# A change to a kernel

A Trainium2 kernel in raw Bass. Each change is traced through the code before it is run; then its result is given, and at the end why.

## The inputs

From the reference program:

~~~python
kernel_name = 'mk_macaron_d2_jaxref_r8_5faf2a'
~~~

The reference program's inputs, by name, type and shape:

~~~text
L0_attn_x: float32 [4, 512, 128]
L0_attn_W_DQ: float32 [128, 32]
L0_attn_W_UQ: float32 [32, 128]
L0_attn_W_QR: float32 [32, 64]
L0_attn_W_DKV: float32 [128, 32]
L0_attn_W_UK: float32 [32, 128]
L0_attn_W_UV: float32 [32, 128]
L0_attn_W_KR: float32 [128, 4]
L0_attn_W_O: float32 [128, 128]
L0_ffn_router_w: float32 [128, 8]
L0_ffn_expert_bias: float32 [8]
L0_ffn_w1: float32 [8, 128, 128]
L0_ffn_w2: float32 [8, 128, 128]
L0_ffn_w3: float32 [8, 128, 128]
L0_ffn_sw1: float32 [128, 128]
L0_ffn_sw2: float32 [128, 128]
L0_ffn_sw3: float32 [128, 128]
L1_attn_gate_W: float32 [1152, 128]
L1_attn_value_W: float32 [128, 128]
L1_attn_gamma: float32 [128]
L1_attn_beta: float32 [128]
L1_ffn_W_in: float32 [2040, 128]
L1_ffn_b_in: float32 [2040]
L1_ffn_W_out: float32 [128, 2040]
~~~

## The kernel

This version passes the check below. Parts that the changes do not touch are left out, as marked.

~~~python
from contextlib import ExitStack
import numpy as np
import concourse.bass as bass
from concourse import mybir
F32 = mybir.dt.float32
F32R = mybir.dt.float32r
BF16 = mybir.dt.bfloat16
ALU = mybir.AluOpType
ACT = mybir.ActivationFunctionType
AX = mybir.AxisListType
P = 128
NB = 4
L = 512
TT = L // P
NE = 8
NX = NE + 1
NH = 16
NPAIR = NH // 2
DL = 32
DH, DR = 8, 4
# ... lines 21 to 26 left out
QK_SCALE = float(1.0 / np.sqrt(np.float32(DH + DR)))
P_LOW = float(np.exp(-80.0 * QK_SCALE))
P_HIGH = float(np.exp(80.0 * QK_SCALE))
N_PHASES = 6
PHASES = ("moe0", "attn", "moe1", "tree0", "mix", "tree1")
# ... lines 32 to 35 left out
def shape_constants():
    ident = np.eye(P, dtype=np.float32)
    sel = np.zeros((P, NE, P), np.float32)
# ... lines 39 to 41 left out
    before = np.broadcast_to(np.tril(np.ones((NE, NE), np.float32), -1).reshape(1, -1), (P, NE * NE))
    path = np.zeros((P, P), np.float32)
    limit = np.zeros((P, 2), np.float32)
    row = {n: r for r, n in enumerate(inner_order())}
    for i in range(P):
        m, weight, rights = 127 + i, 1.0, 0.0
        while m > 0:
            parent = (m - 1) // 2
            right = m == 2 * parent + 2
            path[row[parent], i] = -weight if right else weight
            rights += weight if right else 0.0
            m = parent
            if row[m] == i:
                weight = 8.0
        limit[i] = 7.5 - rights, 0.5 - rights
    inv = np.float32(10000.0) ** (-np.arange(0, DR, 2, dtype=np.float32) / np.float32(DR))
    ang = np.arange(L, dtype=np.float32)[:, None] * inv.astype(np.float32)
    cos = np.repeat(np.cos(ang).astype(np.float32), 2, axis=1).T
# ... lines 60 to 71 stand in the diff
    out = {}
    out["x"] = g["L0_attn_x"]
    up = np.zeros((P, NX, 2, P), f)
    down = np.zeros((P, NX, P), f)
    up[:, 0, 0], up[:, 0, 1], down[:, 0] = g["L0_ffn_sw1"], g["L0_ffn_sw3"], g["L0_ffn_sw2"]
    up[:, 1:, 0] = g["L0_ffn_w1"].transpose(1, 0, 2)
    up[:, 1:, 1] = g["L0_ffn_w3"].transpose(1, 0, 2)
    down[:, 1:] = g["L0_ffn_w2"].transpose(1, 0, 2)
    out["up"], out["down"] = up.reshape(P, -1), down.reshape(P, -1)
    router = np.zeros((P, P), f)
    router[:, :NE] = g["L0_ffn_router_w"]
    out["router"] = router
    out["ebias"] = np.tile(g["L0_ffn_expert_bias"][None, :], (P, 1))
# ... lines 85 to 88 left out
    aw = np.zeros((P, 9, P), f)
    aw[:DL, 0], aw[:DL, 4] = g["L0_attn_W_DQ"].T, g["L0_attn_W_DKV"].T
    aw[:DL, 1], aw[:DL, 5], aw[:DL, 6] = uq, uk, g["L0_attn_W_UV"]
    for c, dims in enumerate(([0, 1, 2, 3], swap)):
        aw[:DL, 2 + c, :P // 2] = qr[:, :, dims].transpose(0, 2, 1).reshape(DL, P // 2)
        aw[:, 7 + c, P // 2:] = np.repeat(g["L0_attn_W_KR"][:, dims], NH, axis=1)
# ... lines 95 to 99 left out
    tin = np.zeros((P, TREES, 2, P), f)
    tout = np.zeros((P, TREES, 2, P), f)
    tb = np.zeros((P, TREES, 2), f)
# ... lines 103 to 108 left out
    mw = np.zeros((P, 10, P), f)
# ... lines 110 to 112 left out
    out["gb"] = np.tile(np.concatenate([g["L1_attn_gamma"], g["L1_attn_beta"]])[None, :], (P, 1))
    for name, a in shape_constants():
        out[name] = a
    return {k: np.ascontiguousarray(v) for k, v in out.items()}
def macaron(nc, d, out, n_phases=6):
    with ExitStack() as ctx:
        def sb(name, shape, dt=F32):
            return ctx.enter_context(nc.sbuf_tensor(name, shape, dt))
        def sem(name):
            return ctx.enter_context(nc.semaphore(name))
        X = sb("X", [P, NB * TT, P])
        xhi = sb("xhi", [P, NB * L], F32R)
        xlo = sb("xlo", [P, NB * L], F32R)
        xn = sb("xn", [P, TT, P])
        stats = sb("stats", [P, TT, 6])
        mv = sb("mv", [P, TT, 2])
        veps = sb("veps", [P, TT])
        rstd = sb("rstd", [P, TT])
        mhalf = sb("mhalf", [P, TT])
        yT = sb("yT", [P, L])
        UP_A, UP_B = slice(0, 4 * P), slice(4 * P, NX * 2 * P)
        ident = sb("ident_s", [P, P])
        before = sb("before_s", [P, NE, NE])
# ... lines 136 to 142 stand in the diff
        down = sb("down_s", [P, NX, P])
        wo = sb("wo_s", [P, P])
        up_hi = sb("up_hi", [P, NX * 2, P], F32R)
        up_lo = sb("up_lo", [P, NX * 2, P], F32R)
        raw_r = sb("raw_r", [P, P])
        router_hi = sb("router_hi", [P, P], F32R)
        router_lo = sb("router_lo", [P, P], F32R)
        sel = sb("sel_s", [P, NE, P], F32R)
        attw_hi = sb("attw_hi", [P, 5, P], F32R)
        attw_lo = sb("attw_lo", [P, 5, P], F32R)
        tin = sb("tin_s", [P, 2, NCH * P], F32R)
        tin_hi, tin_lo = (tin[:, i, :].rearrange("p (a b) -> p a b", a=NCH) for i in range(2))
        path = sb("path_s", [P, P], BF16)
# ... lines 156 to 161 left out
        pb = work[:].rearrange("p (a w) -> p a w", a=4)
        def rows(at, n):
            return work[:, at * L:(at + n) * L].rearrange("p (a l) -> p a l", a=n)
# ... lines 165 to 182 left out
        QS = sb("QS", [P, NPAIR, L], F32R)
        KS = sb("KS", [P, NPAIR, L], F32R)
        avT = sb("avT", [P, L])
        rden = sb("rden", [P, TT, 4])
        att = sb("att", [P, TT, NH, DH])
        attT = yT
# ... lines 189 to 194 left out
        bank = ctx.enter_context(nc.psum_tensor("bank", [P, 8, L], F32))
# ... lines 196 to 206 left out
        s_late = sem("late_consts_loaded")
        s_out = sem("out_stored")
        x_new = sem("x_new")
        ln_stat, ln_agg, ln_eps, ln_rstd, ln_xn = (sem("ln_" + k) for k in ("stat", "agg", "eps", "rstd", "xn"))
        xn_ps, x_hi_ready, x_lo_ready = sem("xn_transposed"), sem("x_hi_ready"), sem("x_lo_ready")
        y_sb, y_ps = sem("y_in_sbuf"), sem("y_token_major")
        w_hi = {k: sem(k + "_hi_ready") for k in ("up", "attw")}
        w_ready = {k: sem(k + "_split") for k in ("up", "router", "sel", "attw", "tin", "mixw", "path", "tout")}
        setup_v, setup_p = sem("vector_setup"), sem("pool_setup")
        S = {}
        for ph in PHASES:
            kind = ph[:-1] if ph[-1].isdigit() else ph
            names = {
# ... lines 220 to 226 stand in the diff
            }[kind]
            S[ph] = {n: sem(f"{ph}_{n}") for n in names}
        def phases():
            for p, name in enumerate(PHASES[:n_phases]):
                yield p, name
        def wait_apart(eng, s, value):
            eng.wait_ge(s, value)
            eng.nop(nofuse=True)
        def over_batches(p, body):
            more = p < n_phases - 1
            for b in range(NB):
                body(b, b == NB - 1, b == 0 or more)
        def summed(p, b):
# ... lines 240 to 252 left out
        def _(sp):
            def load_x(b):
                sp.dma_start(X[:, TT * b:TT * (b + 1), :], d["x"][b].rearrange("(c p) d -> p c d", p=P)).then_inc(s_x[b], 16)
            load_x(0)
            sp.dma_start(ident[:], d["ident"]).then_inc(s_const, 16)
            sp.dma_start(raw_r[:], d["router"]).then_inc(s_moe, 16)
            sp.dma_start(raw[:, UP_A], d["up"][:, UP_A]).then_inc(s_up[0], 16)
            load_x(1)
            sp.dma_start(before[:].rearrange("p a b -> p (a b)"), d["before"]).then_inc(s_moe, 16)
            sp.dma_start(ebias[:], d["ebias"]).then_inc(s_moe, 16)
            sp.dma_start(sel_raw, d["sel"]).then_inc(s_moe, 16)
            sp.dma_start(raw[:, UP_B], d["up"][:, UP_B]).then_inc(s_up[1], 16)
            sp.dma_start(down[:].rearrange("p a b -> p (a b)"), d["down"]).then_inc(s_down, 16)
            load_x(2)
# ... lines 267 to 273 stand in the diff
            sp.dma_start(attw_raw, d["attw"]).then_inc(s_raw["attw"], 16)
            def rows_out(b):
                for tiles, rows, done in (((q_hi, q_lo), q_rows, "q_lo"), ((k_hi, k_lo), k_rows, "k_lo")):
                    sp.wait_ge(S["attn"][done], b + 1)
                    for x in range(2):
                        sp.dma_start(rows[b % 2, x, 0:DH].rearrange("d h l -> (d h) l"), tiles[x].bitcast(F32)).then_inc(s_rows, 16)
                sp.wait_ge(S["attn"]["rot_lo"], b + 1)
                for x, tile in enumerate((r_hi, r_lo[:])):
                    for half, rows in enumerate((q_rows, k_rows)):
                        sp.dma_start(rows[b % 2, x, DH:DH + DR].rearrange("d h l -> (d h) l"),
                                     tile[64 * half:64 * half + 64, :].bitcast(F32)).then_inc(s_rows, 16)
            def slots_in(b, half):
                sp.wait_ge(s_rows, 128 * (b + 1))
                if b:
                    sp.wait_ge(S["attn"]["scores"], 2 * (NPAIR * (b - 1) + 4 * half + 4))
                s4, n = slice(4 * half, 4 * half + 4), DH + DR
                for j in range(2):
                    q, k = (rows[b % 2].rearrange("x d (j s) l -> j (x d) s l", j=2)[j][:, s4, :] for rows in (q_rows, k_rows))
                    r = 64 * j
                    for dst, src in ((QS[r:r + 2 * n, s4, :], q), (QS[r + 2 * n:r + 3 * n, s4, :], q[0:n]),
                                     (KS[r:r + n, s4, :], k[0:n]), (KS[r + n:r + 3 * n, s4, :], k)):
                        sp.dma_start(dst.bitcast(F32), src).then_inc(s_slots[half], 16)
# ... lines 296 to 312 left out
        def _(pool):
            def rstd_of(n):
                pool.wait_ge(ln_eps, n + 1)
                nc.gpsimd.tensor_tensor(rstd[:], veps[:], mhalf[:], ALU.pow).then_inc(ln_rstd, 1)
# ... lines 317 to 321 left out
            rstd_of(0)
            rstd_of(1)
# ... lines 324 to 327 left out
            rstd_of(2)
# ... lines 329 to 333 left out
            def rotated(b):
                s = S["attn"]
                pool.wait_ge(s["rope_cos"], b + 1)
                pool.wait_ge(s["rope_sin"], b + 1)
                nc.gpsimd.tensor_tensor(lgT[:], ck_x[:], lgT[:], ALU.add).then_inc(s["rot"], 1)
                pool.wait_ge(s["rot_hi"], b + 1)
                pool.wait_ge(s_rows, 128 * b)
                nc.gpsimd.tensor_tensor(r_lo[:], lgT[:], r_hi.bitcast(F32), ALU.subtract).then_inc(s["rot_lo"], 1)
            for p, ph in phases():
                s = S[ph]
                if ph == "moe0":
                    rstd_of(NB * (p + 1) - 1)
                    pool.wait_ge(s_late, 128)
                    nc.gpsimd.tensor_copy(path[:], path_raw).then_inc(w_ready["path"], 1)
                    if p < n_phases - 1:
                        for b in range(1, NB):
# ... lines 350 to 360 stand in the diff
                        if b == 0:
                            return
                        pool.wait_ge(S["mix"]["l_eps"], b)
                        nc.gpsimd.tensor_tensor(rstd[:], veps[:], mhalf[:], ALU.pow).then_inc(S["mix"]["l_rstd"], 1)
                    def body(b, last, renorm):
                        pool.wait_ge(s["v_wrap"], b + 1)
                        for i, g in enumerate((2, 5, 8)):
                            if i == 1:
                                mixture_rstd(b)
                            pool.wait_ge(s["gate"], 9 * b + g + 1)
                            pool.wait_ge(s["summed"], at_least(6 * b + 2 * i - 4))
                            sh = PADV + SHIFTS[g]
                            nc.gpsimd.tensor_tensor(prod_p[:, i, :], act_s[:, g % 3, :], vpad[:, sh:sh + L], ALU.mult).then_inc(s["prod_p"], 1)
                        if renorm:
                            rstd_of(NB * (p + 1) + b - 1)
                    over_batches(p, body)
                else:
                    if ph.startswith("tree"):
                        def body(b, last, renorm):
                            for t in range(TREES):
                                if t == 1 and after_mix(p, b):
                                    mixture_rstd(NB)
                                if t == (1 if b == 0 and not after_mix(p, b) else 3):
                                    if renorm:
                                        rstd_of(NB * (p + 1) + b - 1)
                                for i in (2 * t, 2 * t + 1):
                                    pool.wait_ge(s["h_hi"], NCH * b + i + 1)
                                    pool.wait_ge(s["outp"], at_least(NCH * b + i - 3))
                                    nc.gpsimd.tensor_tensor(node_lo[i % 4], h_s[:, i % 4, :], node_hi[i % 4].bitcast(F32),
                                                            ALU.subtract).then_inc(s["h_lo"], 1)
                        over_batches(p, body)
                        continue
                    rstd_of(NB * (p + 1) - 1)
                    if ph == "moe1":
# ... lines 395 to 398 left out
                        if p < n_phases - 1:
                            rstd_of(NB * (p + 1))
                        pool.wait_ge(s_raw["mixw"], 16)
                        split_weights("mixw", mix_hi[:], mix_lo[:], raw[:, 0:10 * P].rearrange("p (a b) -> p a b", a=10))
                        if p < n_phases - 1:
                            for b in range(2, NB):
                                rstd_of(NB * (p + 1) + b - 1)
        @block.scalar
        def _(act):
# ... lines 408 to 452 left out
            for p, ph in phases():
                s = S[ph]
                n0 = NB * (p + 1)
                if ph.startswith("moe"):
                    ahead = p + 1 == A and p < n_phases - 1
                    def body(b, last, renorm):
                        first = b == 0
                        tail_copy(p, b)
                        for i in range(NX):
                            act.wait_ge(s["gate_ps"], NX * b + i + 1)
                            act.wait_ge(s["h"], NX * b + max(i - 1, 0))
                            nc.scalar.activation(act_s[:, i % 2, :], bank[:, i % 2, :], ACT.Silu).then_inc(s["silu"], 1)
                            if first and i == 0:
                                if p == 0:
                                    weights_T(s, 0)
                                    up_high(1, UP_B)
                            if first and i in (1, 3) and p == 0:
                                x_high((i + 1) // 2, (i + 1) // 2)
                            if i == 5 and renorm:
                                x_high(n0 + b - 1, before_of(b))
                            if not last:
                                if i == 2:
                                    router_logits(s, b + 1)
                                if i == 4:
                                    router_exp(s, b + 1)
                                if i == 8:
                                    weights_T(s, b + 1)
                                if ahead and b == NB - 2 and i in (5, 7):
                                    attw_high((i - 5) // 2)
                            elif ahead:
                                if i == 1:
                                    queries_high(0, psR)
                                if i == 2:
                                    keys_high(0, psR)
                                if i == 5:
                                    rot_high(0)
# ... lines 489 to 493 left out
                    over_batches(p, body)
                elif ph == "attn":
                    def av_copy(i):
                        act.wait_ge(s["av"], i + 1)
                        act.wait_ge(s["avt_ps"], i)
                        copy(avT[:], bank[:, psR, :]).then_inc(s["avT"], 1)
                    def att_copy(b):
                        act.wait_ge(s["att_ps"], b + 1)
                        copy(attT[:], bank[:, psH, :]).then_inc(s["attT"], 1)
                    def exp(b, pr, part):
                        act.wait_ge(s["av"], at_least(4 * b + pr // 2 - 1))
                        act.wait_ge(s["scores"], 2 * (NPAIR * b + pr) + part + 1)
                        banks = slice(0, 2) if part == 0 else slice(2, 5)
                        nc.scalar.activation(pb[:, pr % 4, banks.start * L:banks.stop * L], bank[:, banks, :].rearrange("p a l -> p (a l)"),
                                             ACT.Exp, scale=QK_SCALE).then_inc(s["exp"], 1)
                    def body(b, last, renorm):
                        first = b == 0
                        for pr in range(NPAIR):
                            exp(b, pr, 0)
                            if pr == 3 and not first:
                                att_copy(b - 1)
                            exp(b, pr, 1)
                            if pr == 0 and not last:
                                queries_high(b + 1)
                            if pr == 1 and not last:
                                keys_high(b + 1)
                            if pr == 4 and not last:
                                rot_high(b + 1)
                            if last and p < n_phases - 1:
                                if pr == 2:
                                    router_logits(S["moe1"], 0, psH)
                                if pr == 3:
                                    router_exp(S["moe1"], 0)
                                if pr == 7:
                                    weights_T(S["moe1"], 0, psH)
                            if pr == 7 and renorm:
                                x_high(n0 + b - 1, before_of(b), psH)
                            if pr == 1:
                                act.wait_ge(s["v_ps"], b + 1)
                                act.wait_ge(s["av"], 4 * b)
                                copy(v_aug[:, :, :, 0:DH], bank[:, psH, :].rearrange("p (t h e) -> p t h e", t=TT, h=NH)).then_inc(s["v_sb"], 1)
                            if pr % 2 == 1 and not (first and pr == 1):
                                av_copy(4 * b + (pr - 1) // 2 - 1)
# ... lines 537 to 539 left out
                    over_batches(p, body)
                    av_copy(4 * NB - 1)
                    att_copy(NB - 1)
                elif ph.startswith("tree"):
                    def body(b, last, renorm):
                        first = b == 0
                        if first:
                            tail_copy(p, b)
                        for i in range(NCH):
                            act.wait_ge(s["logit_ps"], NCH * b + i + 1)
                            act.wait_ge(s["mask"], at_least(NCH * b + i - 3))
                            nc.scalar.activation(act_s[:, i % 4, :], bank[:, i % 4, :], ACT.Silu,
                                                 bias=tb[:, i:i + 1]).then_inc(s["silu"], 1)
                            if i > 1:
                                node_high(b, i - 2)
                            elif not first:
                                node_high(b - 1, NCH - 2 + i)
                            if i == 0 and after_mix(p, b):
                                x_high(n0 - 2, NB - 2)
                            if i == 3 and not first:
                                tail_copy(p, b)
                            if i == 11 and renorm:
                                x_high(n0 + b - 1, before_of(b))
                    def node_high(b, i):
                        act.wait_ge(s["mask"], NCH * b + i + 1)
# ... lines 565 to 568 left out
                    over_batches(p, body)
                    for i in (NCH - 2, NCH - 1):
                        node_high(NB - 1, i)
                elif ph == "mix":
                    def body(b, last, renorm):
                        first = b == 0
                        if first:
                            tail_copy(p, b)
                        act.wait_ge(s["v_ps"], b + 1)
                        act.wait_ge(s["prod_v"], 6 * b)
                        act.wait_ge(s["prod_p"], 3 * b)
                        copy(vpad[:, PADV:PADV + L], bank[:, psO, :]).then_inc(s["v_sb"], 1)
                        act.wait_ge(s["v_sb"], b + 1)
                        copy(vpad[:, 0:PADV], vpad[:, L:L + PADV])
                        copy(vpad[:, L + PADV:], vpad[:, PADV:2 * PADV]).then_inc(s["v_wrap"], 1)
                        for g in range(9):
                            act.wait_ge(s["gate_ps"], 9 * b + g + 1)
                            if g >= 3:
                                if g % 3 == 2:
                                    act.wait_ge(s["prod_p"], 3 * b + (g - 3) // 3 + 1)
                                else:
                                    act.wait_ge(s["prod_v"], 6 * b + 2 * ((g - 3) // 3) + (g - 3) % 3 + 1)
                            else:
                                act.wait_ge(s["prod_p"], 3 * b)
                                act.wait_ge(s["prod_v"], 6 * b)
                            nc.scalar.activation(act_s[:, g % 3, :], bank[:, g % 3, :], ACT.Sigmoid).then_inc(s["gate"], 1)
                            if g == 2 and not first:
                                tail_copy(p, b)
                            if g == 3 and not first:
                                x_high(n0 + b - 2, before_of(b + NB - 1))
                    over_batches(p, body)
                    act.wait_ge(s["prod_v"], 6 * NB)
                    act.wait_ge(s["prod_p"], 3 * NB)
            if PHASES[n_phases - 1] not in ("attn", "mix"):
                last = S[PHASES[n_phases - 1]]
                done, count = (last["down"], NX * NB) if "down" in last else (last["outp"], NCH * NB)
                y_copy(NB * (n_phases + 1) - 1, done, count)
        @block.vector
        def _(dve):
# ... lines 608 to 618 left out
            def normalised(n, b):
                dve.wait_ge(ln_rstd, n + 1)
                dve.wait_ge(xn_ps, n)
                for c in range(TT):
                    i = V.tensor_scalar(xn[:, c, :].rearrange("p (o d) -> p o d", o=1), X[:, bass.ds(b * TT + c, 1), :], mv[:, c, 0:1], rstd[:, c:c + 1],
                                        ALU.subtract, ALU.mult)
# ... lines 625 to 647 left out
            def mixture_norm(lb):
                m = S["mix"]
                dve.wait_ge(m["l_rstd"], lb + 1)
                for c in range(TT):
                    i = V.tensor_scalar(ln2[:, c, :], yT[:, c * P:(c + 1) * P], mv[:, c, 0:1], rstd[:, c:c + 1],
                                        ALU.subtract, ALU.mult)
                i.then_inc(y_ps, 1)
                dve.wait_ge(y_ps, NB * (PHASES.index("mix")) + lb + 1)
                V.tensor_tensor(ln2[:], ln2[:], gb[:, 0, :].unsqueeze(1).to_broadcast([P, TT, P]), ALU.mult).then_inc(m["l_g"], 1)
                dve.wait_ge(m["l_g"], 2 * lb + 1)
                V.tensor_tensor(ln2[:], ln2[:], gb[:, 1, :].unsqueeze(1).to_broadcast([P, TT, P]), ALU.add).then_inc(m["l_g"], 1)
# ... lines 659 to 682 left out
            def router_1(sM, b, bk):
# ... lines 684 to 689 left out
                V.tensor_tensor(rt[:, 1], rt[:, 0], rsum[:, 0, :].unsqueeze(2).to_broadcast([P, TT, NE]), ALU.subtract).then_inc(sM["r_exp_in"], 1)
            def router_2(sM, b, part):
                c = KR * b + 2
                k = [(0, 4, 6)[part]]
                def step(ins):
                    ins.then_inc(sM["r_chain"], 1)
                    k[0] += 1
                    dve.wait_ge(sM["r_chain"], c + k[0])
                mine = rt[:, 4].unsqueeze(3).to_broadcast([P, TT, NE, NE])
                theirs = rt[:, 4].unsqueeze(2).to_broadcast([P, TT, NE, NE])
                if part == 0:
# ... lines 701 to 703 left out
                    step(V.tensor_tensor(rt[:, 3], rt[:, 2], rsum[:, 2, :].unsqueeze(2).to_broadcast([P, TT, NE]), ALU.mult))
                    step(V.tensor_tensor(rt[:, 4], rt[:, 3], ebias[:].unsqueeze(1).to_broadcast([P, TT, NE]), ALU.add))
                    return
                if part == 1:
                    V.tensor_tensor(rcmp[:, 0], theirs, mine, ALU.is_gt)
                    step(V.tensor_tensor(rcmp[:, 1], theirs, mine, ALU.is_equal))
                    step(V.tensor_tensor(rcmp[:, 1], rcmp[:, 1], before[:].unsqueeze(1).to_broadcast([P, TT, NE, NE]), ALU.mult))
# ... lines 711 to 713 left out
                step(V.scalar_tensor_tensor(rt[:, 6], rt[:, 5], 2.0, rt[:, 3], ALU.is_lt, ALU.mult))
# ... lines 715 to 731 left out
            def roped(b, part, bk=psT):
                if b == 0 and part == 0:
                    dve.wait_ge(s_late, 128)
                dve.wait_ge(S["attn"]["prep_ps"], 4 * b + 3 + part)
                dve.wait_ge(S["attn"]["rot_lo"], b)
                name = ("rope_cos", "rope_sin")[part]
                V.tensor_tensor((ck_x, lgT)[part][:], bank[:, bk, :], (rope_cos, rope_sin)[part][:], ALU.mult).then_inc(S["attn"][name], 1)
            for p, ph in phases():
                s = S[ph]
                n0 = NB * (p + 1)
                if ph.startswith("moe"):
                    ahead = p + 1 == A and p < n_phases - 1
                    def body(b, last, renorm):
                        first = b == 0
                        for i in range(NX):
# ... lines 747 to 765 left out
                            if not last:
# ... lines 767 to 783 left out
                            if i:
                                dve.wait_ge(s["bc_ps"], NE * b + i)
                                V.tensor_tensor(a, a, bank[:, psG, :], ALU.mult).then_inc(s["sg"], 1)
                                dve.wait_ge(s["sg"], NE * b + i)
                            dve.wait_ge(s["up_ps"], j + 1)
                            V.tensor_tensor(h_s[:, i % 2, :], a, bank[:, 2 + i % 2, :], ALU.mult).then_inc(s["h"], 1)
                    if p == 0:
# ... lines 791 to 793 left out
                        dve.wait_ge(s_moe, 64)
                        V.tensor_copy(router_hi[:], raw_r[:]).then_inc(setup_v, 1)
                        dve.wait_ge(setup_v, 1)
                        V.tensor_tensor(router_lo[:], raw_r[:], router_hi[:].bitcast(F32), ALU.subtract).then_inc(w_ready["router"], 1)
                        x_low(0, 0)
                        up_low(0, UP_A)
                        V.tensor_copy(sel[:].rearrange("p a b -> p (a b)"), sel_raw).then_inc(w_ready["sel"], 1)
                        router_1(s, 0, psR)
                        dve.wait_ge(s_x[1], 16)
                        normalise(1, 1)
                        dve.wait_ge(setup_p, 4)
                        for part in range(3):
                            router_2(s, 0, part)
                    over_batches(p, body)
# ... lines 808 to 822 stand in the diff
                        V.reciprocal(rden[:], o[:, :, :, DH]).then_inc(s["rden"], 1)
                        dve.wait_ge(s["rden"], i + 1)
                        V.tensor_tensor(att[:, :, 4 * g:4 * g + 4, :], o[:, :, :, 0:DH],
                                        rden[:].unsqueeze(3).to_broadcast([P, TT, 4, DH]), ALU.mult).then_inc(s["att"], 1)
                    def body(b, last, renorm):
                        first = b == 0
                        for pr in range(NPAIR):
                            if pr in (4, 6) or pr in (0, 2) and not first:
                                heads(4 * b + (pr - 4) // 2, (pr // 2 + 2) % 4)
                            clip(b, pr, 0)
                            if not last:
                                if pr == 0:
                                    queries_low(b + 1)
                                if pr == 1:
                                    keys_low(b + 1)
                                if pr in (2, 3):
                                    roped(b + 1, pr - 2)
                            if pr == 5:
                                tail_add(p, b, renorm, psH)
                            if pr == 6 and renorm:
                                normalised(n0 + b - 1, before_of(b))
                            if last and p < n_phases - 1:
                                if pr == 3:
                                    router_1(S["moe1"], 0, psH)
                                if pr in (4, 5, 6):
                                    router_2(S["moe1"], 0, pr - 4)
                            if pr == 7 and renorm:
                                x_low(n0 + b - 1, before_of(b), psH)
                            clip(b, pr, 1)
                    over_batches(p, body)
# ... lines 853 to 857 left out
                elif ph.startswith("tree"):
                    def body(b, last, renorm):
# ... lines 860 to 863 left out
                        for t in range(TREES):
# ... lines 865 to 880 left out
                            for c in range(2):
# ... lines 882 to 885 left out
                                V.scalar_tensor_tensor(h_s[:, (i + c) % 4, :], bank[:, 6 + t % 2, :], limit[:, c:c + 1],
                                                       act_s[:, (i + c) % 4, :], ALU.is_lt, ALU.mult).then_inc(s["mask"], 1)
                    over_batches(p, body)
                elif ph == "mix":
                    def body(b, last, renorm):
                        first = b == 0
                        dve.wait_ge(s["v_wrap"], b + 1)
                        for i, g in enumerate((0, 1, 3, 4, 6, 7)):
                            j = 6 * b + i
                            dve.wait_ge(s["gate"], 9 * b + g + 1)
                            sh = PADV + SHIFTS[g]
                            k = i // 2
                            if i % 2 == 0:
                                dve.wait_ge(s["summed"], at_least(6 * b + 2 * k - 5))
                            dst = prod_v[:, k, :] if i % 2 == 0 else prod_v2[:, k % 2, :]
                            V.tensor_tensor(dst, act_s[:, g % 3, :], vpad[:, sh:sh + L], ALU.mult).then_inc(s["prod_v"], 1)
                            if i % 2:
                                dve.wait_ge(s["prod_v"], 6 * b + i + 1)
                                V.tensor_tensor(prod_v[:, k, :], prod_v[:, k, :], dst, ALU.add).then_inc(s["pair_v"], 1)
                            if i == 2:
                                tail_stats(p, b)
                            if i == 4:
                                tail_norm(p, b)
                                tail_add(p, b, False)
                            if i == 0 and not first:
                                normalised(n0 + b - 2, before_of(b + NB - 1))
                            if i == 3 and not first:
                                x_low(n0 + b - 2, before_of(b + NB - 1))
                        normalise(n0 + b - 1, before_of(b))
                    over_batches(p, body)
# ... lines 916 to 918 left out
        def _(pe):
# ... lines 920 to 966 left out
            def attw_products(k, bk=psR):
# ... lines 968 to 971 left out
                at = 4 * k * P
                ins = mm(bank[:, bk, 0:(3 - k) * P], attw_raw[:, at:at + P], attw_raw[:, at + P:at + (4 - k) * P], start=True, stop=(k == 1))
                if k == 0:
                    ins = mm(bank[:, bk, P:3 * P], ident[:], attw_raw[:, 7 * P:9 * P], start=False, stop=True)
                ins.then_inc(S["attn"]["w_ps"], 1)
# ... lines 977 to 986 left out
            for p, ph in phases():
                s = S[ph]
                n0 = NB * (p + 1)
                if ph.startswith("moe"):
# ... lines 991 to 996 left out
                    def body(b, last, renorm):
                        first = b == 0
                        for i in range(NX):
# ... lines 1000 to 1020 left out
                            if not last:
# ... lines 1022 to 1042 left out
                    over_batches(p, body)
                    ysb += NB
                elif ph == "attn":
                    def scores(b, pr, part):
                        i = NPAIR * b + pr
                        if pr % 4 == 0:
                            pe.wait_ge(s_slots[pr // 4], 128 * (b + 1))
                        pe.wait_ge(s["exp"], at_least(2 * i - 1 + part))
                        order = (((0, 0, 0, 0), (1, 0, 1, 0)),
                                 ((1, 2, 4, L // 2), (0, 3, 2, 0), (1, 3, 3, 0), (0, 1, 2, P), (1, 1, 3, P), (0, 2, 4, 0)))[part]
                        for j, kt, bk, col in order:
                            r = slice(64 * j, 64 * j + 3 * (DH + DR))
                            if (j, kt) == (0, 2):
                                pe.wait_ge(s["half"], i + 1)
                            ins = mm(bank[:, bk, col:col + L - P * kt], KS[r, pr, kt * P:(kt + 1) * P], QS[r, pr, kt * P:L], start=True, stop=True)
                            if (j, kt) == (1, 2):
                                ins.then_inc(s["half"], 1)
                        ins.then_inc(s["scores"], 1)
# ... lines 1061 to 1067 stand in the diff
                        for q in range(4):
                            c = at + stride * (q % 2)
                            ins = mm(bank[32 * q:32 * q + 32, psR, kt * P:L], v_aug[:, kt, 4 * g + q, :],
                                     pb[:, (2 * g + q // 2) % 4, c:c + L - P * kt], start=(kt == 0), stop=(kt == 2))
                        if kt == 2:
                            ins.then_inc(s["av"], 1)
                    def heads_T(i):
                        pe.wait_ge(s["avT"], i + 1)
                        shared(s["att"], i + 1)
                        for c in range(TT):
                            ins = xpose(bank[:, psH, c * P:(c + 1) * P], avT[:, c * P:(c + 1) * P])
                        ins.then_inc(s["avt_ps"], 1)
                    def att_T(b):
                        pe.wait_ge(s["att"], 4 * b + 4)
                        shared(s["attT"], b + 1)
                        for c in range(TT):
                            ins = xpose(bank[:, psH, c * P:(c + 1) * P], att[:, c].rearrange("p h e -> p (h e)"))
                        ins.then_inc(s["att_ps"], 1)
                    def output(b):
                        pe.wait_ge(s["attT"], b + 1)
                        shared(x_new, NB * p + b + 1, psH)
                        for c in range(TT):
                            ins = mm(bank[:, psH, c * P:(c + 1) * P], attT[:, c * P:(c + 1) * P], wo[:], start=True, stop=True)
                        ins.then_inc(y_ps, 1)
                    def batch_values(b):
                        shared(s["v_sb"], b + 1)
                        hi, lo = (attw[:, 4, :] for attw in (attw_hi, attw_lo))
                        for c in range(TT):
                            at = slice(b * L + c * P, b * L + (c + 1) * P)
                            dst = bank[:, psH, c * P:(c + 1) * P]
                            mm(dst, xhi[:, at], hi, start=(c == 0), stop=False)
                            mm(dst, xhi[:, at], lo, start=False, stop=False)
                            ins = mm(dst, xlo[:, at], hi, start=False, stop=(c == TT - 1))
                        ins.then_inc(s["v_ps"], 1)
                    def body(b, last, renorm):
                        first = b == 0
                        for pr in range(NPAIR):
                            nb, npr = (b, pr + 1) if pr < NPAIR - 1 else (b + 1, 0)
                            nxt = not (last and pr == NPAIR - 1)
                            if nxt:
                                scores(nb, npr, 0)
# ... lines 1109 to 1114 left out
                            if nxt:
                                scores(nb, npr, 1)
                            if pr < 4 and not last:
# ... lines 1118 to 1124 left out
                            if last and p < n_phases - 1:
# ... lines 1126 to 1143 left out
                    scores(0, 0, 0)
                    pe.wait_ge(y_sb, ysb)
                    pe.wait_ge(x_lo_ready, n0 - 1)
                    scores(0, 0, 1)
                    over_batches(p, body)
                    heads_T(4 * NB - 2)
                    for part in range(4):
                        values(NB, part // 2, part % 2)
                    if p < n_phases - 1:
                        pe.wait_ge(s["exp"], 2 * NPAIR * NB)
# ... lines 1154 to 1160 left out
                elif ph.startswith("tree"):
# ... lines 1162 to 1166 left out
                    def count(b, t):
# ... lines 1168 to 1170 left out
                        pe.wait_ge(s["mask"], at_least(NCH * b + 2 * t - 2))
# ... lines 1172 to 1180 left out
                    def body(b, last, renorm):
                        first = b == 0
                        if first:
                            pe.wait_ge(x_lo_ready, NB * p + 1)
                            logits(0, 0)
                            logits(0, 1)
                        for t in range(TREES):
                            nb, nt = (b, t + 1) if t < TREES - 1 else (b + 1, 0)
                            nxt = not (last and t == TREES - 1)
                            if nxt and nt == 0:
                                pe.wait_ge(x_lo_ready, NB * p + b + 2)
                            if nxt:
                                logits(nb, 2 * nt)
                            count(b, t)
                            if nxt:
                                logits(nb, 2 * nt + 1)
                            if t == 0 and after_mix(p, b):
                                xn_T(n0 - 2)
                            if t == (0 if first else 2):
                                tail_T(p, b, renorm)
                            if t == 5 and renorm:
                                xn_T(n0 + b - 1)
                            if t or not first:
                                for i in (2 * t - 2, 2 * t - 1):
                                    out_mm(b if t else b - 1, i % NCH)
# ... lines 1206 to 1209 left out
                    over_batches(p, body)
# ... lines 1211 to 1213 left out
                elif ph == "mix":
                    def add_product(b, j):
# ... lines 1216 to 1223 left out
                        for c in range(TT):
                            ins = mm(bank[:, psG, c * P:(c + 1) * P], src[:, c * P:(c + 1) * P], ident[:],
                                     start=(j == 0 and c == 0), stop=(j == 5 and c == TT - 1))
                        ins.then_inc(s["summed"], 1)
                    def body(b, last, renorm):
                        pe.wait_ge(x_lo_ready, NB * p + b + 1)
                        if b == 0:
                            pe.wait_ge(y_sb, ysb)
                        else:
                            pe.wait_ge(s["v_sb"], b)
                        three(bank[:, psO, :], mix_hi[:, 0, :], mix_lo[:, 0, :], b).then_inc(s["v_ps"], 1)
                        for g in range(9):
                            pe.wait_ge(s["gate"], 9 * b + max(g - 2, 0))
                            three(bank[:, g % 3, :], mix_hi[:, g + 1, :], mix_lo[:, g + 1, :], b).then_inc(s["gate_ps"], 1)
                            if g in (3, 4, 6, 8):
                                add_product(b, (3, 4, 6, 8).index(g))
                            elif g < 2 and not (b == 0):
                                add_product(b - 1, g + 4)
                            if g == 2:
                                tail_T(p, b, renorm)
                            if g == 3 and not (b == 0):
                                xn_T(n0 + b - 2)
                    pe.wait_ge(w_ready["mixw"], 1)
                    over_batches(p, body)
# ... lines 1248 to 1253 left out
def kernel(**inputs):
# ... lines 1255 to 1259 left out
    d = {name: nc.dram_tensor("in_" + name, a.shape, _mybir.dt.float32, kind="ExternalInput").ap() for name, a in arrays.items()}
    out = nc.dram_tensor("out", arrays["x"].shape, _mybir.dt.float32, kind="ExternalOutput").ap()
# ... lines 1262 to 1264 left out
~~~

## The check

Each version is built for the chip and then run in the instruction-level simulator with its race detector on. The run must end, and the outputs must be finite and agree with the reference within bounds. A version can fail by a data race, a semaphore race, a deadlock, NaN or inf, wrong values, a read of memory that it has not written, or a refusal by the build. The simulator fills memory that was never written with NaN and refuses most reads of bytes that still belong to an earlier tile.

## Change 1, to the kernel above

~~~diff
--- before.py
+++ after.py
@@ -60,12 +60,10 @@
     sin = np.repeat(np.sin(ang).astype(np.float32), 2, axis=1).T * np.array([-1, 1, -1, 1], np.float32)[:, None]
     rope_cos, rope_sin = (np.tile(np.repeat(a, NH, axis=0), (2, 1)) for a in (cos, sin))
     k, q = np.arange(P)[:, None], np.arange(P)[None, :]
-    cap = np.where(k <= q, np.float32(P_HIGH), np.float32(0)).astype(np.float32)
-    high = np.full((P, P), P_HIGH, np.float32)
-    caps = np.concatenate([cap, cap, cap, cap, cap, high, cap, high], axis=1)
+    tri = (k <= q).astype(np.float32)
     return [("ident", ident), ("sel", sel.reshape(P, -1)), ("before", np.ascontiguousarray(before)),
             ("path", path), ("limit", limit), ("rope_cos", rope_cos), ("rope_sin", rope_sin),
-            ("caps", caps)]
+            ("tri", np.concatenate([tri, tri], axis=1))]
 def lay_out(x):
     g = {k: np.asarray(v) for k, v in x.items()}
     f = np.float32
@@ -136,7 +134,7 @@
         limit = sb("limit_s", [P, 2])
         rope_cos = sb("rope_cos_s", [P, L])
         rope_sin = sb("rope_sin_s", [P, L])
-        caps = sb("caps_s", [P, 2, L])
+        tri = sb("tri_s", [P, 2, P])
         ebias = sb("ebias_s", [P, NE])
         gb = sb("gb_s", [P, 2, P])
         tb = sb("tb_s", [P, NCH])
@@ -220,7 +218,7 @@
                 "moe": ("gate_ps", "up_ps", "bc_ps", "silu", "sg", "h", "down", "lg_ps", "lg_sb", "lgt_ps",
                         "r_exp_in", "r_exp", "r_chain", "ghl", "ghl_ps", "gT"),
                 "attn": ("w_ps", "prep_ps", "q_hi", "q_lo", "k_hi", "k_lo", "rope_cos", "rope_sin", "rot", "rot_hi", "rot_lo",
-                         "v_ps", "v_sb", "half", "scores", "exp", "clip", "av", "avT", "avt_ps", "rden", "att", "att_ps", "attT"),
+                         "v_ps", "v_sb", "half", "scores", "exp", "clip", "mask", "av", "avT", "avt_ps", "rden", "att", "att_ps", "attT"),
                 "tree": ("logit_ps", "silu", "dec", "cnt", "mask", "h_hi", "h_lo", "outp"),
                 "mix": ("v_ps", "v_sb", "v_wrap", "gate_ps", "gate", "prod_v", "pair_v", "prod_p", "summed",
                         "l_stat", "l_agg", "l_eps", "l_rstd", "l_g"),
@@ -267,7 +265,7 @@
             load_x(3)
             for t, name in ((rope_cos, "rope_cos"), (rope_sin, "rope_sin"), (limit, "limit"), (tb, "tb"), (wo, "wo")):
                 sp.dma_start(t[:], d[name]).then_inc(s_late, 16)
-            for t, name in ((caps, "caps"), (gb, "gb")):
+            for t, name in ((tri, "tri"), (gb, "gb")):
                 sp.dma_start(t[:].rearrange("p a b -> p (a b)"), d[name]).then_inc(s_late, 16)
             sp.dma_start(path_raw, d["path"]).then_inc(s_late, 16)
             sp.wait_ge(w_ready["up"], 2)
@@ -350,11 +348,25 @@
                             rstd_of(NB * (p + 1) + b - 1)
                         rotated(0)
                 elif ph == "attn":
-                    def body(b, last, renorm):
-                        if not last:
-                            rotated(b + 1)
-                        if renorm:
-                            rstd_of(NB * (p + 1) + b - 1)
+                    def mask(b, pr, part):
+                        pool.wait_ge(s["clip"], 2 * (NPAIR * b + pr) + part + 1)
+                        if part == 0:
+                            t = pb[:, pr % 4, 0:2 * L].rearrange("p (j l) -> p j l", j=2)[:, :, 0:P]
+                            ins = nc.gpsimd.tensor_tensor(t, t, tri[:], ALU.mult)
+                        else:
+                            t = pb[:, pr % 4, 2 * L:4 * L].rearrange("p (j k l) -> p j k l", j=2, k=4)[:, :, 0:2, :]
+                            nc.gpsimd.tensor_tensor(t, t, tri[:].unsqueeze(2).to_broadcast([P, 2, 2, P]), ALU.mult)
+                            t = pb[:, pr % 4, 4 * L:5 * L].rearrange("p (j k l) -> p j k l", j=2, k=2)[:, :, 0, :]
+                            ins = nc.gpsimd.tensor_tensor(t, t, tri[:], ALU.mult)
+                        ins.then_inc(s["mask"], 1)
+                    def body(b, last, renorm):
+                        for pr in range(NPAIR):
+                            if pr == 4 and not last:
+                                rotated(b + 1)
+                            mask(b, pr, 0)
+                            if pr == 5 and renorm:
+                                rstd_of(NB * (p + 1) + b - 1)
+                            mask(b, pr, 1)
                     over_batches(p, body)
                 elif ph == "mix":
                     def mixture_rstd(b):
@@ -808,15 +820,9 @@
                 elif ph == "attn":
                     def clip(b, pr, part):
                         dve.wait_ge(s["exp"], 2 * (NPAIR * b + pr) + part + 1)
-                        w = P * (1 + part)
-                        t = pb[:, pr % 4, 2 * L * part:2 * L * (part + 1)].rearrange("p (j l) -> p j l", j=2)
-                        cap = caps[:, 0, 0:2 * w].rearrange("p (j l) -> p j l", j=2)
-                        V.scalar_tensor_tensor(t[:, :, 0:w], t[:, :, 0:w], P_LOW, cap, ALU.max, ALU.min)
-                        ins = V.tensor_scalar(t[:, :, w:L], t[:, :, w:L], P_LOW, P_HIGH, ALU.max, ALU.min)
-                        if part:
-                            t = pb[:, pr % 4, 4 * L:5 * L]
-                            ins = V.scalar_tensor_tensor(t, t, P_LOW, caps[:, 1, :], ALU.max, ALU.min)
-                        ins.then_inc(s["clip"], 1)
+                        at, w = ((0, 2 * L), (2 * L, 3 * L))[part]
+                        t = pb[:, pr % 4, at:at + w]
+                        V.tensor_scalar(t, t, P_LOW, P_HIGH, ALU.max, ALU.min).then_inc(s["clip"], 1)
                     def heads(i, g):
                         dve.wait_ge(s["avt_ps"], i + 1)
                         o = bank[:, psH, :].rearrange("p (t h e) -> p t h e", t=TT, h=4)
@@ -1061,7 +1067,7 @@
                     def values(b, pr, part):
                         b, g = (b - 1, 3) if pr < 2 else (b, (pr - 2) // 2)
                         kt, at, stride = ((0, 0, L), (1, 2 * L + P, L), (3, 2 * L, L), (2, 4 * L, L // 2))[2 * (pr % 2) + part]
-                        pe.wait_ge(s["clip"], 2 * (NPAIR * b + 2 * g + 1) + (1 if kt == 0 else 2))
+                        pe.wait_ge(s["mask"], 2 * (NPAIR * b + 2 * g + 1) + (1 if kt == 0 else 2))
                         if kt == 0:
                             pe.wait_ge(s["v_sb"], b + 1)
                             pe.wait_ge(s["avT"], at_least(4 * b + g))
~~~

### Trace

1. The diff, hunk by hunk.
 - `shape_constants`: `caps` [128, 1024] becomes `tri`, two copies of `k <= q`, [128, 256].
 - SBUF: `caps` [P, 2, L] becomes `tri` [P, 2, P].
 - Semaphores: attn gains `mask`.
 - SP: the load of `caps` on `s_late` becomes the load of `tri`.
 - Pool, attn: a new `mask(b, pr, part)` multiplies parts of `pb` in place. `rotated(b+1)` moves to pr 4 and `rstd_of` to pr 5.
 - DVE: `clip` becomes one `tensor_scalar` per part.
 - PE: `values` waits on `mask` instead of `clip`.

2. Does `tri` arrive before its first read? The `s_late` increments are rope_cos, rope_sin, limit, tb, wo (5), tri, gb (2) and path (1): 8 × 16 = 128. Pool ran `pool.wait_ge(s_late, 128)` in moe0, outside any condition other than the phase, and the masks come later on that queue. The DMA shape is [P, 256] against `tri[:]` flattened to 256. The new tile takes 1 KiB per partition against 4 KiB before. This closes.

3. Do the masked columns match the old ones? Old part 0 used w = 128, giving columns 0:128 of each 512 block with `cap`. The new form is `[:, :, 0:P]` of `p j l`, the same columns. Old part 1 used w = 256 in the two blocks of 2L:4L with cap, cap. The new view has j=2, k=4, l=128 and takes k 0:2, again columns 0:256. Old 4L:5L held cap, high, cap, high; the new j=2, k=2 view takes k = 0, that is 0:128 and 256:384.
 The layout from `scores` agrees. Bank 2 holds kt 3 at 0 and kt 1 at P, bank 3 likewise, and bank 4 holds kt 2 at 0 and at 256. Each diagonal block is the first 128 columns of its kt run.

4. Are the values equal? The old form was min(max(x, P_LOW), 0) = 0 where masked and a clip elsewhere. The new form clips everything first, so an exp overflow becomes P_HIGH, which is finite, and then times 0 gives 0. Times 1 leaves the rest. The clip ranges are 0:2L and 2L:5L, which are exactly the ranges that `exp` writes (banks 0:2 and 2:5). No unwritten column is read and no inf meets a 0.

5. Are the operands legal? Pool reads and writes SBUF only (`pb` is a view of `work`, `tri` is SBUF), so the PSUM ban is not touched. The largest pattern is [P, 2, 2, 128], a partition dimension and three free ones; the broadcast is a zero step on the read side. Shapes: [P,2,128] against `tri[:]`, and [P,2,2,P] against the broadcast. The dtype line of `work` is left out. The old DVE code already combined this view with an F32 tile, and Pool writes an F32R tile from F32 inputs elsewhere.

6. RAW from clip to mask. DVE increments `clip` once per (b, pr, part), in the order (pr,0), (pr,1). Mask waits for `2*(NPAIR*b+pr)+part+1`. For b=0, pr=0 that is 1 and 2; for b=1, pr=3, part 1 it is 2·11+2 = 24; for b=3, pr=7, part 1 it is 64. The total of increments is 4·8·2 = 64. Each wait names its own clip, and only DVE increments.

7. Part 1 has two Pool multiplies, and only the second increments. Can `mask` rise while the first is unfinished? The Trainium skill's GPSIMD page says that a core starts instruction N+1 once it finishes its share of N, and that an instruction completes when all eight cores are done. So completion of the second implies every core finished the first. The two write disjoint columns, and neither reads partitions of another core.

8. RAW from mask to PE. For group g, `values` waits `2*(8b+2g+1)+1` for kt 0 and +2 otherwise: pair 2g+1, part 0 or 1. Pair 2g was masked earlier in order. b=0, g=0 gives 3 and 4; `values(NB, ...)` becomes b=3, g=3, giving 63 and 64, both reached. Columns that only DVE wrote are ordered too, since Pool waited for that clip before it incremented.

9. WAR on the slot. `exp(b, pr, ·)` overwrites slot pr%4 after `av >= 4b + pr//2 - 1`. For b=0, pr=4 that is av 1, group 0, whose products waited mask 4 and so had pairs 0 and 1 finished, both parts. For pr=5 the same count 1 covers pair 1. For b=1, pr=0 it is 3, group 2, pairs 4 and 5, slots 0 and 1. Pool never touches a slot after the corresponding `av`. The next clip follows the next exp.

10. Can Pool's new order close a cycle at `rotated(b+1)`? It is issued after masks of pairs 0..3. It waits `rope_cos` and `rope_sin` at b+2, made by DVE at pr 2 and 3 after PE's preparations. PE before those needs `values` of group 0, i.e. mask through pair 1. It then waits `rot_hi`, which ACT issues after `exp(b,4,1)`. That needs av 4b+1 (mask of pair 1) and `scores(b,4,1)`, which needs exp of pair 3. None needs mask of pair 4 or later. `s_rows >= 128(b+1)` is batch b's rows, which had to land before `scores(b, ...)` could start. No cycle.

11. And at `rstd_of` inside pr 5? DVE runs `clip(b,5,0)`, `tail_add`, then `clip(b,5,1)`; Pool runs mask 5,0, the rstd, then mask 5,1, in the same place. DVE waits for the rstd first at pr 6 in `normalised`. PE's next need, `values` at pr 6, is for mask (5,0) and then (5,1), exactly the points at which it needed the clips; at pr 4 and 5 it needs pair 3. Part of PE's tail sits in left-out lines, but the changed waits add no requirement beyond DVE's existing order. The sequence of n is unchanged: 7, 8, 9, 10 in attn, then 11 in moe1. For b=3 there is no `rotated`, as before.

12. Removed waits: DVE lost only its read of `caps`, whose `s_late` wait remains in `roped` for the rope tables. The phase tail on ACT is `av_copy(15)`, waiting av 16, which implies mask 64, so moe1 scratch written behind it is safe. What guards the mixw load stands in left-out lines. One more semaphore is added; the printed per-phase lists come to about 90, under the 256 on the core, of which some are reserved.

13. Weighing. The riskiest new access is Pool's in-place write of `pb` between clip and the PE read, with slot reuse four pairs later. It is closed by `pe.wait_ge(s["mask"], ...)` together with exp's `av` wait. The second risk, Pool blocking in `rotated` or `rstd_of`, closes by steps 10 and 11. No fault is found on the printed lines, so the forecast is a pass, with residue in the hidden dtype and hidden waits.

Verdict before the run: it passes the check (chance of passing: 88 in 100).

### Result

The version passed the check. It also gave the right result on a Trainium2 chip.

## Why change 1 passed

A near version deadlocked:

~~~text
DeadlockException: Deadlock detected!
simulate(): machine quiescent with 18 timeline(s) still parked — deadlock:
  core 0 I-1137: parked on SemWait { wait: SyncWait { sync_type: semaphore, id: 124, ant_name: Some("xn_transposed"), wait_mode: sem_ge_imm, wait_value: Some(8), wait_reg: None }, receive_overhead_ns: 8 }
  core 0 I-135: parked on SemWait { wait: SyncWait { sync_type: semaphore, id: 160, ant_name: Some("attn_q_lo"), wait_mode: sem_ge_imm, wait_value: Some(3), wait_reg: None }, receive_overhead_ns: 0 }
[cut]
~~~

From that version to this one:

~~~diff
--- before.py
+++ after.py
@@ -364,7 +364,7 @@
                             if pr == 4 and not last:
                                 rotated(b + 1)
-                            if pr == 7 and renorm:
+                            mask(b, pr, 0)
+                            if pr == 5 and renorm:
                                 rstd_of(NB * (p + 1) + b - 1)
-                            mask(b, pr, 0)
                             mask(b, pr, 1)
                     over_batches(p, body)
~~~

The weakest place is where Pool computes `rstd_of` among the masks, because DVE needs that result in the middle of its clips. For pr 6, DVE issues `clip(b, 6, 0)`, then `normalised(n0 + b - 1, ...)` with `dve.wait_ge(ln_rstd, n + 1)`, and only then `clip(b, 6, 1)`. Pool must therefore issue the rstd before `mask(b, 6, 1)`, which waits for that last clip. The line `if pr == 5 and renorm:` does so, between the two masks of pair 5.

The near version had `if pr == 7 and renorm:`. Pool first had to pass `mask(b, 6, 1)`, whose wait at b=0 is 2·6+1+1 = 14 clips. DVE had given 13 and waited for `ln_rstd` 8, since n = 8+0-1 = 7. Each waited for the other.

The message fits b=0 of attn. Its `xn_transposed` 8 is the transpose of n=7, wanted likely by ACT's `x_high(7, ...)`, whose body is left out. Its `attn_q_lo` 3 is `rows_out(2)`, which needs a split that DVE makes only in b=1. The message does not show the DVE and Pool waits. The deciding rule, that each queue stops at its own wait, rests on the code and fits the message.

The trace in hindsight. The forecast was right. Step 11 decided it: it found that DVE "waits for the rstd first at pr 6 in `normalised`" and that Pool issues it between the masks of pair 5. It did not spell out the limit, that the rstd must precede `mask(b, 6, 1)`. The counts 24, 63, 64 and the sequence 7, 8, 9, 10, 11 recount correctly.

Step 5 left the dtype of `work` open, step 10 leaned on PE preparations that are left out, and step 12 left the mixw guard open. The pass settles that the build accepts the operands and that the simulated run has no cycle. The chip's right result is a separate run.

To carry over. When an engine gains in-order work that waits on another engine's stream, place its older duties by the consumer's order: here the rstd that DVE waits for between two clips must be issued before Pool's wait on the second clip.
